# A change to a kernel

A Trainium2 kernel in Tile for eight cores. Each change is traced through the code before it is run; then its result is given, and at the end why.

## The inputs

From the reference program:

~~~python
kernel_name = 'mk_decoder_preln_d1_seqx_r8_a9c4f9'
~~~

The reference program's inputs, by name, type and shape, before any split over the cores:

~~~text
x: bfloat16 [32, 100, 256]
ctx_512: bfloat16 [32, 1444, 64]
L0_attn_Wq: bfloat16 [256, 256]
L0_attn_bq: bfloat16 [256]
L0_attn_Wk: bfloat16 [256, 256]
L0_attn_bk: bfloat16 [256]
L0_attn_Wv: bfloat16 [256, 256]
L0_attn_bv: bfloat16 [256]
L0_attn_Wg: bfloat16 [256, 256]
L0_attn_bg: bfloat16 [256]
L0_attn_Wo: bfloat16 [256, 256]
L0_attn_bo: bfloat16 [256]
L0_attn_gn_w: bfloat16 [256]
L0_attn_gn_b: bfloat16 [256]
L0_attn_decay: bfloat16 [16]
L0_xattn_Wq: bfloat16 [2048, 256]
L0_xattn_w_kc_q: bfloat16 [16, 128, 192]
L0_xattn_w_kc_kv: bfloat16 [16, 128, 64]
L0_xattn_W_qr: bfloat16 [16, 192, 64]
L0_xattn_W_kr: bfloat16 [16, 64, 64]
L0_xattn_Wo: bfloat16 [256, 2048]
L0_ffn_w1: bfloat16 [704, 256]
L0_ffn_w2: bfloat16 [704, 256]
L0_ffn_w3: bfloat16 [256, 704]
~~~

## The kernel

This version passes the check below. Lines that stand in the diff are not repeated here, as marked.

~~~python
import numpy as np
import ml_dtypes
import concourse.bass as bass
import concourse.tile as tile
from concourse import mybir
BF = mybir.dt.bfloat16
F32 = mybir.dt.float32
ALU = mybir.AluOpType
AF = mybir.ActivationFunctionType
AX = mybir.AxisListType
N_CORES = 8
B, S, E, H, HD = 4, 100, 256, 16, 16
K, DQ, R, DC, L = 128, 192, 64, 64, 1444
# ... lines 14 to 20 stand in the diff
    ax = ("core_a", "core_b", "hbm")
    return {
        "x": (ax, None, None),
        "ctx_512": (ax, None, None),
        "L0_xattn_Wo": (None, ax),
        "L0_xattn_w_kc_kv": (ax, None, None),
        "L0_ffn_w1": (ax, None),
        "L0_ffn_w2": (ax, None),
        "L0_ffn_w3": (None, ax),
    }
def _rope_tables(length, dim):
    inv = (1.0 / 10000.0 ** (np.arange(0, dim, 2, dtype=np.float32) / np.float32(dim))).astype(np.float32)
    f = np.arange(length, dtype=np.float32)[:, None] * inv[None, :]
    return np.repeat(np.sin(f), 2, axis=-1), np.repeat(np.cos(f), 2, axis=-1)
def _bf(a):
    return np.ascontiguousarray(a).astype(ml_dtypes.bfloat16)
# ... lines 37 to 45 stand in the diff
    cq = cos[:, q]
    sq = np.where((q < 96)[None], sin[:, far], -sin[:, far])
    qt = np.stack([cq, sq], 0).transpose(2, 0, 3, 1)
    sin, cos = _rope_tables(L, DC)
    sg = np.concatenate([-sin[:, :32], sin[:, 32:]], -1)
    kt = np.zeros((128, 2, LT, DC), np.float32)
    for n, t in enumerate((cos, sg)):
        kt[:, n, :LMAIN] = t[: 128 * LMAIN].reshape(128, LMAIN, DC)
        kt[:LTAIL, n, LMAIN] = t[128 * LMAIN:]
    c["c2"] = _bf(np.concatenate([qt.reshape(128, -1), kt.reshape(128, -1)], 1))
    return c
def kernel(tc, ins, outs):
    nc = tc.nc
    V, G, A, T, SY = nc.vector, nc.gpsimd, nc.scalar, nc.tensor, nc.sync
    out = outs[0]
    consts = {k: nc.inline_tensor(v, name="tab_" + k) for k, v in _constants().items()}
    import contextlib
    st = contextlib.ExitStack()
    with st:
        wp = st.enter_context(tc.sbuf_pool(name="wp", bufs=1))
        wk = st.enter_context(tc.sbuf_pool(name="wk", bufs=2))
        w1p = st.enter_context(tc.sbuf_pool(name="w1p", bufs=1))
        ms = st.enter_context(tc.psum_pool(name="ms", bufs=2))
        sc = st.enter_context(tc.psum_pool(name="sc", bufs=2))
        avp = st.enter_context(tc.psum_pool(name="avp", bufs=1))
        rot = [0]
        spread = [True]
        def psum(shape, dt=F32):
            n = int(np.prod(shape[1:]))
            rot[0] += 1
            if spread[0] and rot[0] % 2:
                t = sc.tile([128, 1024 if dt == F32 else 2048], dt, name="s", tag="s")
            else:
                t = ms.tile([128, 512 if dt == F32 else 1024], dt, name="mt", tag="mt")
            ap = t[0:shape[0], 0:n]
            if len(shape) == 3:
                ap = ap.rearrange("p (a b) -> p a b", a=shape[1])
            return ap
        def nat(key, t, sl):
# ... lines 85 to 126 stand in the diff
        SY.dma_start(out=wkv[:], in_=ins["L0_xattn_w_kc_kv"][:, :, :].rearrange("h k d -> k h d"))
        w12n = wp.tile([FP, 2, E], BF, name="w12n")
        SY.dma_start(out=w12n[:, 0, :], in_=ins["L0_ffn_w1"][:, :])
# ... lines 130 to 174 stand in the diff
            V.bn_aggr(out=mv[:], in_=stt[:])
# ... lines 176 to 182 stand in the diff
                T.transpose(p[:, k, :], src[:, k * 128:(k + 1) * 128], ident[0:S, 0:S])
            evac(eng, dst[:], p)
        wa = wp.tile([128, 2, 8, 3, 128], BF, name="wa", tag="t12")
        def prep_a():
            for g in range(8):
                ps = [psum([128, 2, DQ]) for _ in range(2)]
                for k in range(2):
                    for s_ in range(2):
                        for t in range(2):
                            T.matmul(ps[t][:, k, :], wxq[64 * t:64 * t + 64, g, s_, k * 128:(k + 1) * 128],
# ... lines 193 to 198 stand in the diff
            G.memset(wqb[0:64, :, :, :, 64:128].bitcast(F32), 0.0)
            G.memset(wqb[64:128, :, :, :, 0:64].bitcast(F32), 0.0)
            for t in range(2):
                o = 64 * t
# ... lines 203 to 216 stand in the diff
                for k in range(2):
                    T.transpose(p[:, t, k * 128:(k + 1) * 128], wxo[:, k, t * 128:(t + 1) * 128], ident)
            woT = wp.tile([128, 2, E], BF, name="woT")
            V.tensor_copy(out=woT[:], in_=p)
            p = psum([128, E])
            for t in range(2):
                T.matmul(p[64 * t:64 * t + 64, :], wkv[:, t, :], woT[:, t, :], start=True, stop=True)
            V.tensor_copy(out=pay[:, PM:PM + E], in_=p)
            p = psum([128, 4, FP], BF)
            for n in range(2):
                for k in range(2):
                    T.transpose(p[:, 2 * n + k, :], w12n[:, n, k * 128:(k + 1) * 128], ident[0:FP, 0:FP])
            V.tensor_copy(out=pay[:, P1:P1 + 4 * FP], in_=p.rearrange("p a b -> p (a b)"))
            p = psum([FP, 2, 128], BF)
            for k in range(2):
                T.transpose(p[:, k, :], w3n[:, k, :], ident)
            V.tensor_copy(out=pay[0:FP, P3:P3 + E], in_=p.rearrange("p a b -> p (a b)"))
# ... lines 234 to 239 stand in the diff
        def prep_ffn():
            gs = wp.tile([128, 3], F32, name="gs")
            V.tensor_reduce(out=gs[:], in_=gat[:, :, PS:PS + 6].bitcast(F32).rearrange("p r n -> p n r"), axis=AX.X, op=ALU.add)
            p = psum([128, 3])
            T.matmul(p, onesf[:], gs[:], start=True, stop=True)
            thr = wp.tile([128, 2, 3], F32, name="thr")
            V.tensor_scalar(out=thr[:, 0, :], in0=p, scalar1=1.0 / (FH * E), scalar2=FFN_EPS, op0=ALU.mult, op1=ALU.add)
            V.tensor_scalar(out=thr[:, 1, :], in0=thr[:, 0, :], scalar1=-0.5, scalar2=None, op0=ALU.mult)
            V.tensor_scalar(out=thr[:, 0, :], in0=thr[:, 0, :], scalar1=0.5, scalar2=None, op0=ALU.mult)
            for n, (o, w, np_) in enumerate(((P1, 176, 128), (P2, 176, 128), (P3, 256, FP))):
                src = gat[0:np_, :, o:o + w]
# ... lines 251 to 270 stand in the diff
                for c in range(4):
                    for k in range(2):
# ... lines 273 to 289 stand in the diff
            for i in range(4):
                pr = psum([S, 4, S])
                for c in range(4):
                    T.matmul(pr[:, c, :], qk[32 * i:32 * i + 32, 1, c, :], qk[32 * i:32 * i + 32, 0, c, :], start=True, stop=True)
                V.tensor_tensor(out=rd[:, 4 * i:4 * i + 4, :], in0=pr, in1=dmat[:, 4 * i:4 * i + 4, :], op=ALU.mult)
            pa = psum([S, H, HD + 1])
            for h in range(H):
# ... lines 297 to 305 stand in the diff
            V.tensor_tensor(out=sm[:, 3, :], in0=a[:, :, HD], in1=a[:, :, HD], op=ALU.mult)
            V.tensor_scalar(out=sm[:, 3, :], in0=sm[:, 3, :], scalar1=1.0, scalar2=LN_EPS, op0=ALU.max, op1=ALU.mult)
# ... lines 308 to 332 stand in the diff
            for m in range(6):
                p = psum([128, 4, S])
                for j in range(4):
                    g, c = divmod(4 * m + j, 3)
                    for k in range(2):
                        T.matmul(p[:, j, :], wa[:, k, g, c, :], xnT[:, k, :], start=(k == 0), stop=(k == 1))
                src = p
                if eng is A:
                    qb = wk.tile([128, 4, S], BF, name="qb")
                    A.copy(out=qb[:], in_=p)
                    src = qb[:]
                o = m % 3
                for u in range(2):
                    V.tensor_tensor(out=uv[:, u, 4 * m:4 * m + 4, :], in0=src, in1=qtab[:, u, o:o + 4, :], op=ALU.mult)
            qr = wk.tile([128, 2, 4, S], BF, name="qr")
            for m in range(2):
                p = psum([128, 4, S])
                for j in range(4):
                    g = 4 * m + j
                    for u in range(2):
                        for c in range(3):
                            T.matmul(p[:, j, :], wqb[:, u, g, c, :], uv[:, u, 3 * g + c, :], start=(u == 0 and c == 0), stop=(u == 1 and c == 2))
                evac(eng, qr[:, m], p)
            for m in range(2):
# ... lines 357 to 368 stand in the diff
            eng.tensor_tensor(out=t1[:], in0=ctn[:, b], in1=ktab[:, 0], op=ALU.mult)
            eng.tensor_tensor(out=t2[:, :, 0:32], in0=ctn[:, b, :, 32:64], in1=ktab[:, 1, :, 0:32], op=ALU.mult)
            eng.tensor_tensor(out=t2[:, :, 32:64], in0=ctn[:, b, :, 0:32], in1=ktab[:, 1, :, 32:64], op=ALU.mult)
            kd = w1p.tile([128, LT, 2, DC], BF, name="kd")
            eng.tensor_tensor(out=kd[:, :, 0, :], in0=t1[:], in1=t2[:], op=ALU.add)
            eng.tensor_copy(out=kd[:, :, 1, :], in_=kd[:, :, 0, :])
            eng.tensor_copy(out=kvr[:, b, :, 0:DC], in_=kd[:, :, 0, :])
            for g in range(2):
                p = psum([128, 6, 128], BF)
                for c in range(6):
# ... lines 379 to 434 stand in the diff
            V.tensor_tensor(out=x2[:, b, :], in0=po, in1=x1[:, b, :], op=ALU.add)
# ... lines 436 to 442 stand in the diff
            for hf in range(2):
                ps = []
                for w in range(2):
                    p = psum([FP, 4, S])
                    for c in range(4):
                        for k in range(2):
                            o = w * 176 + k * FP
                            T.matmul(p[:, c, :], tq[:, 4 * hf + c, o:o + FP], xnT[:, k, :], start=(k == 0), stop=(k == 1))
                    ps.append(p)
                th = wk.tile([FP, 4, S], F32, name="fth")
                A.activation(out=th[:], in_=ps[0], func=AF.Tanh, scale=-0.5)
                V.scalar_tensor_tensor(out=hid[:, 4 * hf:4 * hf + 4, :], in0=th[:], scalar=1.0, in1=ps[1], op0=ALU.add, op1=ALU.mult)
            po = psum([S, E])
# ... lines 456 to 479 stand in the diff
        ffn(0, V)
        cns[2] = attention(2)
# ... lines 482 to 489 stand in the diff
        ev2 = [wp.tile([S, 2, N_CORES, E], BF, name="ev%d" % i, tag=("t8", "t12")[i]) for i in range(2)]
        ev = [ev2[b // 2][:, b % 2] for b in range(B)]
        ov = out[:, :, :].rearrange("(r b) s e -> s r b e", b=B)
        with tc.collective(replica_groups=[list(range(8))], shared_outs=[e[:] for e in ev2], sems=B) as cc:
            for b in range(B):
                cc.remote_dma_broadcast_einops(ev[b], ys[b][:], remote_sem=cc.sems[b], repeat="R p f -> S p R f")
            for b in range(B):
                cc.wait_inc(cc.sems[b], 16, acquire=[ev[b]])
                SY.dma_start(out=ov[:, :, b, :], in_=ev[b])
~~~

## The check

Each version is built for the chip and then run in the instruction-level simulator with its race detector on. The run must end, and the outputs must be finite and agree with the reference within bounds. A version can fail by a data race, a semaphore race, a deadlock, NaN or inf, wrong values, a read of memory that it has not written, or a refusal by the build. The simulator fills memory that was never written with NaN and refuses most reads of bytes that still belong to an earlier tile. Tile gives a tile its slot at its first write; tiles of one tag take their slots in the order in which the code first writes them, while other ready work may be reordered; a deadlock over slots is found when the kernel is built.

## Change 1, to the kernel above

~~~diff
--- before.py
+++ after.py
@@ -14,7 +14,7 @@
 FH, FC, FP = 704, 8, 88
 LT, LMAIN, LTAIL = 12, 11, 36
 PM, P1, P2, P3, PS, PW = 0, 256, 432, 608, 864, 872
-NCH = 13
+NCH = 14
 LN_EPS = 1e-5
 FFN_EPS = 1e-8
 def input_shard_spec():
@@ -37,9 +37,11 @@
 def _constants():
     c = {}
     d = np.arange(S)[None, :] - np.arange(S)[:, None]
+    sel = np.zeros((128, 2 * S), np.float32)
+    sel[0, :S], sel[0, S:] = 1.0, 2.0
     dm = np.zeros((128, 2 * S), np.float32)
     dm[:S] = np.stack([np.maximum(d, 0), (d >= 0).astype(np.float32)], 1).reshape(S, 2 * S)
-    c["c1"] = _bf(np.concatenate([np.eye(128, dtype=np.float32), dm], 1))
+    c["c1"] = _bf(np.concatenate([np.eye(128, dtype=np.float32), dm, sel], 1))
     sin, cos = _rope_tables(S, DQ)
     q = 3 * (np.arange(128)[:, None] % 64) + np.arange(6)[None, :] % 3
     far = (q + 96) % DQ
@@ -85,42 +87,45 @@
             SY.dma_start(out=t[sl] if sl is not None else t[:], in_=ins["L0_attn_" + key][:, :].rearrange("(k p) n -> p k n", p=128))
         xt = wp.tile([S, B, E], BF, name="xt")
         SY.dma_start(out=xt[:, 0, :], in_=ins["x"][0])
-        c1 = wp.tile([128, 128 + 2 * S], BF, name="c1")
+        c1 = wp.tile([128, 128 + 4 * S], BF, name="c1")
         A.dma_start(out=c1[:], in_=consts["c1"][:, :])
         wqn = wp.tile([128, 2, E], BF, name="wqn")
         wkn = wp.tile([128, 2, E], BF, name="wkn")
+        brow = wp.tile([128, 7, E], BF, name="brow")
+        dec = wp.tile([S, H], BF, name="dec")
+        wvg = wp.tile([128, 2, 2 * E], BF, name="wvg")
         nat("Wq", wqn, None)
         A.dma_start(out=wkn[:], in_=ins["L0_attn_Wk"][:, :].rearrange("(k p) n -> p k n", p=128))
-        brow = wp.tile([128, 7, E], BF, name="brow")
-        dec = wp.tile([S, H], BF, name="dec")
-        G.dma_start(out=dec[:], in_=ins["L0_attn_decay"][None, :].to_broadcast([S, H]))
-        for n, key in enumerate(("bq", "bk", "bv", "bg", "bo", "gn_w", "gn_b")):
-            (A if n < 2 else G).dma_start(out=brow[:, n, :], in_=ins["L0_attn_" + key][None, :].to_broadcast([128, E]))
-        wvg = wp.tile([128, 2, 2 * E], BF, name="wvg")
         nat("Wv", wvg, (slice(None), slice(None), slice(0, E)))
         nat("Wg", wvg, (slice(None), slice(None), slice(E, 2 * E)))
-        wkq = wp.tile([128, 8, 2, DQ], BF, name="wkq")
-        SY.dma_start(out=wkq[:], in_=ins["L0_xattn_w_kc_q"][:, :, :].rearrange("(g t) (p s) q -> (t p) g (s q)", t=2, s=2))
+        for n, key in enumerate(("bq", "bk", "bv", "bg", "bo", "gn_w", "gn_b")):
+            if n == 2:
+                A.dma_start(out=dec[:], in_=ins["L0_attn_decay"][None, :].to_broadcast([S, H]))
+            A.dma_start(out=brow[:, n, :], in_=ins["L0_attn_" + key][None, :].to_broadcast([128, E]))
+        wkq = wp.tile([128, 8, 2, DQ], BF, name="wkq", tag="t6")
         wxq = wp.tile([128, 8, 2, E], BF, name="wxq", tag="t8")
+        wkqv = ins["L0_xattn_w_kc_q"][:, :, :].rearrange("(g t) (p s) q -> (t p) g (s q)", t=2, s=2)
         wxqv = ins["L0_xattn_Wq"][:, :].rearrange("(g p s) n -> p g (s n)", g=8, s=2)
         for hh in range(2):
+            SY.dma_start(out=wkq[:, 4 * hh:4 * hh + 4].rearrange("p g s n -> p g (s n)"), in_=wkqv[:, 4 * hh:4 * hh + 4])
             SY.dma_start(out=wxq[:, 4 * hh:4 * hh + 4].rearrange("p g s n -> p g (s n)"), in_=wxqv[:, 4 * hh:4 * hh + 4])
         won = wp.tile([128, 2, E], BF, name="won")
         nat("Wo", won, None)
         wqc = wp.tile([128, 8, 3, 64], BF, name="wqc")
         SY.dma_start(out=wqc[:].rearrange("p g t r -> p g (t r)"), in_=ins["L0_xattn_W_qr"][:, :, :].rearrange("(g t) (p s) r -> (t p) g (s r)", t=2, s=3))
+        ctn = wp.tile([128, B, LT, DC], BF, name="ctn")
+        V.memset(ctn[:, :, LMAIN, :], 0.0)
         c2 = wp.tile([128, 12 * S + 2 * LT * DC], BF, name="c2")
         SY.dma_start(out=c2[:], in_=consts["c2"][:, :])
+        SY.dma_start(out=ctn[:, 0:1, 0:LMAIN, :], in_=ins["ctx_512"][0:1, 0:128 * LMAIN, :].rearrange("b (p c) d -> p b c d", p=128))
+        SY.dma_start(out=ctn[0:LTAIL, :, LMAIN, :], in_=ins["ctx_512"][:, 128 * LMAIN:, :].rearrange("b p d -> p b d"))
         wkrn = wp.tile([128, 8, 128], BF, name="wkrn")
-        G.memset(wkrn[:].bitcast(F32), 0.0)
+        V.memset(wkrn[:].bitcast(F32), 0.0)
         wkr = ins["L0_xattn_W_kr"][:, :, :].rearrange("(p t) d r -> t d p r", t=2)
         SY.dma_start(out=wkrn[0:64, :, 0:64], in_=wkr[0])
         SY.dma_start(out=wkrn[64:128, :, 64:128], in_=wkr[1])
-        ctn = wp.tile([128, B, LT, DC], BF, name="ctn")
-        G.memset(ctn[:, :, LMAIN, :], 0.0)
-        SY.dma_start(out=ctn[:, 0:1, 0:LMAIN, :], in_=ins["ctx_512"][0:1, 0:128 * LMAIN, :].rearrange("b (p c) d -> p b c d", p=128))
-        SY.dma_start(out=ctn[0:LTAIL, :, LMAIN, :], in_=ins["ctx_512"][:, 128 * LMAIN:, :].rearrange("b p d -> p b d"))
         SY.dma_start(out=xt[:, 1:, :], in_=ins["x"][1:].rearrange("b s e -> s b e"))
+        SY.dma_start(out=ctn[:, 1:, 0:LMAIN, :], in_=ins["ctx_512"][1:, 0:128 * LMAIN, :].rearrange("b (p c) d -> p b c d", p=128))
         wxo = wp.tile([128, 2, 256], BF, name="wxo")
         SY.dma_start(out=wxo[:], in_=ins["L0_xattn_Wo"][:, :].rearrange("(k p) n -> p k n", p=128))
         wkv = wp.tile([128, 2, DC], BF, name="wkv")
@@ -130,45 +135,51 @@
         SY.dma_start(out=w12n[:, 1, :], in_=ins["L0_ffn_w2"][:, :])
         w3n = wp.tile([128, 2, FP], BF, name="w3n")
         SY.dma_start(out=w3n[:], in_=ins["L0_ffn_w3"][:, :].rearrange("(k p) n -> p k n", p=128))
-        SY.dma_start(out=ctn[:, 1:, 0:LMAIN, :], in_=ins["ctx_512"][1:, 0:128 * LMAIN, :].rearrange("b (p c) d -> p b c d", p=128))
         ident = c1[:, 0:128]
-        dtab = c1[0:S, 128:].rearrange("p (a b) -> p a b", a=2)
+        dtab = c1[0:S, 128:128 + 2 * S].rearrange("p (a b) -> p a b", a=2)
+        sel1 = c1[:, 128 + 2 * S:128 + 3 * S]
+        sel2 = c1[:, 128 + 3 * S:128 + 4 * S]
         qtab = c2[:, 0:12 * S].rearrange("p (u c s) -> p u c s", u=2, c=6)
         ktab = c2[:, 12 * S:].rearrange("p (u c d) -> p u c d", u=2, c=LT)
         mhalf = wp.tile([128, H], F32, name="mhalf")
         G.memset(mhalf[:], -0.5)
         onesf = wp.tile([128, 128], F32, name="onesf")
-        G.memset(onesf[:], 1.0)
+        x1 = wp.tile([S, B, E], F32, name="x1")
+        v1 = [wp.tile([S, H, HD + 1], BF, name="v1_%d" % b) for b in range(B)]
+        V.memset(v1[0][:, :, HD:], 1.0)
+        qz = [wp.tile([128, 2, 8, S], BF, name="qz%d" % b) for b in range(B)]
         wpad = wp.tile([128, 2, 2, 16, 32], BF, name="wpad")
-        V.memset(wpad[:].bitcast(F32), 0.0)
-        bpad = wp.tile([128, 2, 16, 32], BF, name="bpad")
-        V.memset(bpad[:].bitcast(F32), 0.0)
-        for n, w in enumerate((wqn, wkn)):
-            wv_ = w[:].rearrange("p k (h d) -> p k h d", d=16)
-            bv_ = brow[:, n, :].rearrange("p (h d) -> p h d", d=16)
-            scl = 0.25 if n == 0 else 1.0
-            V.tensor_scalar(out=wpad[:, n, :, :, 0:16], in0=wv_, scalar1=scl, scalar2=None, op0=ALU.mult)
-            V.tensor_scalar(out=bpad[:, n, :, 0:16], in0=bv_, scalar1=scl, scalar2=None, op0=ALU.mult)
-        bt = psum([128, 8, 128], BF)
-        for n in range(2):
-            for c in range(4):
-                T.transpose(bt[:, n * 4 + c, :], bpad[:, n, 4 * c:4 * c + 4, :].rearrange("p h d -> p (h d)"), ident)
+        bpad = wp.tile([128, 2, 16, 32], BF, name="bpad", tag="t2")
         bcol = wp.tile([128, 8], F32, name="bcol")
-        V.tensor_copy(out=bcol[:], in_=bt[:, :, 0])
         dmat = wp.tile([S, H, S], BF, name="dmat")
         darg = wp.tile([S, H, S], F32, name="darg", tag="t10")
-        decv = dec[:].rearrange("p (c i) -> p i c", c=4)
-        for i in range(4):
-            G.tensor_tensor(out=darg[:, 4 * i:4 * i + 4], in0=dtab[:, 0:1, :].to_broadcast([S, 4, S]),
-                            in1=decv[:, i, :].unsqueeze(2).to_broadcast([S, 4, S]), op=ALU.mult)
-        A.activation(out=dmat[:], in_=darg[:], func=AF.Exp)
-        V.tensor_tensor(out=dmat[:], in0=dmat[:], in1=dtab[:, 1:2, :].to_broadcast([S, H, S]), op=ALU.mult)
+        def prep_r():
+            V.memset(wpad[:].bitcast(F32), 0.0)
+            V.memset(bpad[:].bitcast(F32), 0.0)
+            for n, w in enumerate((wqn, wkn)):
+                wv_ = w[:].rearrange("p k (h d) -> p k h d", d=16)
+                bv_ = brow[:, n, :].rearrange("p (h d) -> p h d", d=16)
+                scl = 0.25 if n == 0 else 1.0
+                V.tensor_scalar(out=wpad[:, n, :, :, 0:16], in0=wv_, scalar1=scl, scalar2=None, op0=ALU.mult)
+                V.tensor_scalar(out=bpad[:, n, :, 0:16], in0=bv_, scalar1=scl, scalar2=None, op0=ALU.mult)
+            bt = psum([128, 8, 128], BF)
+            for n in range(2):
+                for c in range(4):
+                    T.transpose(bt[:, n * 4 + c, :], bpad[:, n, 4 * c:4 * c + 4, :].rearrange("p h d -> p (h d)"), ident)
+            V.tensor_copy(out=bcol[:], in_=bt[:, :, 0])
+        def prep_d():
+            decv = dec[:].rearrange("p (c i) -> p i c", c=4)
+            for i in range(4):
+                V.tensor_tensor(out=darg[:, 4 * i:4 * i + 4], in0=dtab[:, 0:1, :].to_broadcast([S, 4, S]),
+                                in1=decv[:, i, :].unsqueeze(2).to_broadcast([S, 4, S]), op=ALU.mult)
+            A.activation(out=dmat[:], in_=darg[:], func=AF.Exp)
+            V.tensor_tensor(out=dmat[:], in0=dmat[:], in1=dtab[:, 1:2, :].to_broadcast([S, H, S]), op=ALU.mult)
         def evac(eng, out, in_):
             if eng is A:
                 A.copy(out=out, in_=in_)
             else:
                 eng.tensor_copy(out=out, in_=in_)
-        def layernorm(src, dst):
+        def layernorm(src, dst, eng=None):
             stt = wk.tile([S, 6], F32, name="st6")
             V.bn_stats(out=stt[:], in_=src)
             mv = wk.tile([S, 2], F32, name="mv")
@@ -176,7 +187,7 @@
             rs = wk.tile([S, 2], F32, name="rs")
             V.tensor_scalar(out=rs[:, 0:1], in0=mv[:, 1:2], scalar1=LN_EPS, scalar2=None, op0=ALU.add)
             G.tensor_tensor(out=rs[:, 1:2], in0=rs[:, 0:1], in1=mhalf[0:S, 0:1], op=ALU.pow)
-            V.tensor_scalar(out=dst, in0=src, scalar1=mv[:, 0:1], scalar2=rs[:, 1:2], op0=ALU.subtract, op1=ALU.mult)
+            (eng or V).tensor_scalar(out=dst, in0=src, scalar1=mv[:, 0:1], scalar2=rs[:, 1:2], op0=ALU.subtract, op1=ALU.mult)
         def transpose_tok(src, dst, eng):
             p = psum([128, 2, S], BF)
             for k in range(2):
@@ -193,6 +204,15 @@
                                      wkq[64 * t:64 * t + 64, g, s_, :], start=(s_ == 0), stop=(s_ == 1))
                 for t in range(2):
                     A.copy(out=wa[:, :, g, :, 64 * t:64 * t + 64], in_=ps[t].rearrange("p k (q s) -> p k s q", s=3))
+        def rsqrt(y, v, tmp):
+            I32 = mybir.dt.int32
+            V.tensor_scalar(out=tmp.bitcast(I32), in0=v.bitcast(I32), scalar1=1, scalar2=None, op0=ALU.logical_shift_right)
+            V.tensor_scalar(out=y.bitcast(I32), in0=tmp.bitcast(I32), scalar1=-1, scalar2=0x5f3759df, op0=ALU.mult, op1=ALU.add)
+            V.tensor_scalar(out=v, in0=v, scalar1=-0.5, scalar2=None, op0=ALU.mult)
+            for _ in range(2):
+                V.tensor_tensor(out=tmp, in0=y, in1=y, op=ALU.mult)
+                V.tensor_tensor(out=tmp, in0=tmp, in1=v, op=ALU.mult)
+                V.scalar_tensor_tensor(out=y, in0=tmp, scalar=1.5, in1=y, op0=ALU.add, op1=ALU.mult)
         wkrT = wp.tile([128, 8, 128], BF, name="wkrT")
         wqb = wp.tile([128, 2, 8, 3, 128], BF, name="wqb")
         def prep_q():
@@ -203,14 +223,14 @@
                 V.tensor_copy(out=wqb[o:o + 64, 0, :, :, o:o + 64], in_=wqc[o:o + 64])
                 for hf in range(2):
                     d0, s0 = o + 32 * hf, o + 32 * (1 - hf)
-                    V.tensor_copy(out=wqb[d0:d0 + 32, 1, :, :, o:o + 64], in_=wqc[s0:s0 + 32])
+                    G.tensor_copy(out=wqb[d0:d0 + 32, 1, :, :, o:o + 64], in_=wqc[s0:s0 + 32])
             p = psum([128, 8, 128], BF)
             for i in range(8):
                 T.transpose(p[:, i, :], wkrn[:, i, :], ident)
             V.tensor_copy(out=wkrT[:], in_=p)
         gat = wp.tile([128, 8, PW], BF, name="gat")
         def prep_shared():
-            pay = wp.tile([128, PW], BF, name="pay")
+            pay = wp.tile([128, PW], BF, name="pay", tag="t2")
             G.memset(pay[:].bitcast(F32), 0.0)
             p = psum([128, 2, E], BF)
             for t in range(2):
@@ -234,6 +254,7 @@
             psf = pay[:, PS:PS + 6].bitcast(F32)
             V.tensor_reduce(out=psf[0:FP, 0:2], in_=w12n[:], axis=AX.X, op=ALU.add, apply_absolute_value=True)
             V.tensor_reduce(out=psf[:, 2:3], in_=w3n[:].rearrange("p c n -> p (c n)"), axis=AX.X, op=ALU.add, apply_absolute_value=True)
+            G.memset(onesf[:], 1.0)
             with tc.collective(replica_groups=[list(range(8))], shared_outs=[gat[:]], sems=1) as cc:
                 cc.remote_dma_broadcast_einops(gat[:].bitcast(mybir.dt.int32), pay[:].bitcast(mybir.dt.int32), remote_sem=cc.sems[0], repeat="R p f -> S p R f")
                 cc.wait_inc(cc.sems[0], 16, acquire=[gat[:]])
@@ -251,20 +272,14 @@
                 dst = tq[0:np_, :, o - P1:o - P1 + w]
                 V.tensor_scalar(out=dst, in0=src, scalar1=thr[0:np_, 0, n:n + 1], scalar2=None, op0=ALU.is_gt)
                 V.tensor_scalar(out=src, in0=src, scalar1=thr[0:np_, 1, n:n + 1], scalar2=None, op0=ALU.is_lt)
-                G.tensor_tensor(out=dst, in0=src, in1=dst, op=ALU.subtract)
+                for r in range(0, 8, 2):
+                    G.tensor_tensor(out=dst[:, r:r + 2], in0=src[:, r:r + 2], in1=dst[:, r:r + 2], op=ALU.subtract)
         tq = wp.tile([128, 8, PS - P1], BF, name="tq", tag="t10")
-        x1 = wp.tile([S, B, E], F32, name="x1")
-        x2 = x1
-        v1 = [wp.tile([S, H, HD + 1], BF, name="v1_%d" % b) for b in range(B)]
-        for b in range(B):
-            G.memset(v1[b][:, :, HD:], 1.0)
-        qpT = wp.tile([128, 8, B * S], BF, name="qpT")
-        def retention(b, eng):
+        def retention_a(b, eng):
             xn = wk.tile([S, E], BF, name="xn")
-            layernorm(xt[:, b, :], xn[:])
+            layernorm(xt[:, b, :], xn[:], G if b else V)
             xnT = wk.tile([128, 2, S], BF, name="xnT")
             transpose_tok(xn, xnT, eng)
-            G.tensor_tensor(out=x1[:, b, :], in0=xt[:, b, :], in1=brow[0:S, 4, :], op=ALU.add)
             qk = wk.tile([128, 2, 4, S], BF, name="qk")
             for t in range(2):
                 p = psum([128, 4, S])
@@ -273,17 +288,16 @@
                         T.matmul(p[:, c, :], wpad[:, t, k, 4 * c:4 * c + 4, :].rearrange("p h d -> p (h d)"), xnT[:, k, :], start=(k == 0), stop=(k == 1))
                 V.tensor_tensor(out=qk[:, t], in0=p, in1=bcol[:, t * 4:t * 4 + 4].unsqueeze(2).to_broadcast([128, 4, S]), op=ALU.add)
             p = psum([S, 2, E])
+            pf = p.rearrange("p a b -> p (a b)")
             for k in range(2):
-                T.matmul(p.rearrange("p a b -> p (a b)"), xnT[:, k, :], wvg[:, k, :], start=(k == 0), stop=(k == 1))
-            V.tensor_tensor(out=v1[b][:, :, 0:HD], in0=p[:, 0, :].rearrange("p (h d) -> p h d", d=HD),
-                            in1=brow[0:S, 2, :].rearrange("p (h d) -> p h d", d=HD), op=ALU.add)
-            z = w1p.tile([S, E], F32, name="z")
-            V.tensor_tensor(out=z[:], in0=p[:, 1, :], in1=brow[0:S, 3, :], op=ALU.add)
+                T.matmul(pf, xnT[:, k, :], wvg[:, k, :], start=(k == 0), stop=False)
+            T.matmul(pf, sel1, brow[:, 2:4, :].rearrange("p a b -> p (a b)"), start=False, stop=True)
+            evac(eng, v1[b][:, :, 0:HD], p[:, 0, :].rearrange("p (h d) -> p h d", d=HD))
             th = w1p.tile([S, E], F32, name="th")
-            A.activation(out=th[:], in_=z[:], func=AF.Tanh, scale=0.5)
-            sl = w1p.tile([S, E], F32, name="sl")
-            V.scalar_tensor_tensor(out=sl[:], in0=th[:], scalar=1.0, in1=z[:], op0=ALU.add, op1=ALU.mult)
-            gwb = w1p.tile([S, 2, E], F32, name="gwb")
+            A.activation(out=th[:], in_=p[:, 1, :], func=AF.Tanh, scale=0.5)
+            sl = w1p.tile([S, E], BF, name="sl")
+            V.scalar_tensor_tensor(out=sl[:], in0=th[:], scalar=1.0, in1=p[:, 1, :], op0=ALU.add, op1=ALU.mult)
+            gwb = w1p.tile([S, 2, E], BF, name="gwb")
             for u in range(2):
                 G.tensor_tensor(out=gwb[:, u, :], in0=sl[:], in1=brow[0:S, 5 + u, :], op=ALU.mult)
             rd = wk.tile([S, H, S], BF, name="rd")
@@ -297,9 +311,12 @@
                 c, i = divmod(h, 4)
                 T.matmul(pa[:, h, :], rd[:, 4 * i + c, :], v1[b][:, h, :], start=True, stop=True)
             a = w1p.tile([S, H, HD + 1], F32, name="a")
-            V.tensor_copy(out=a[:], in_=pa)
+            evac(eng, a[:], pa)
+            return a, gwb
+        def retention_b(b, eng, a, gwb):
             av = a[:, :, 0:HD]
-            sm = wk.tile([S, 6, H], F32, name="sm")
+            sm = wk.tile([S, 8, H], F32, name="sm")
+            rsb = wk.tile([S, H], BF, name="rsb")
             sq = w1p.tile([S, H, HD], F32, name="sq")
             G.tensor_tensor(out=sq[:], in0=av, in1=av, op=ALU.mult)
             V.tensor_reduce(out=sm[:, 0, :], in_=av, axis=AX.X, op=ALU.add)
@@ -308,25 +325,27 @@
             V.tensor_scalar(out=sm[:, 0, :], in0=sm[:, 0, :], scalar1=1.0 / HD, scalar2=None, op0=ALU.mult)
             V.tensor_tensor(out=sm[:, 2, :], in0=sm[:, 0, :], in1=sm[:, 0, :], op=ALU.mult)
             V.tensor_tensor(out=sm[:, 3, :], in0=sm[:, 3, :], in1=sm[:, 2, :], op=ALU.subtract)
+            t1 = w1p.tile([S, H, HD], BF, name="t1")
+            t1f = t1[:].rearrange("p h d -> p (h d)")
+            V.tensor_tensor(out=t1[:], in0=av, in1=sm[:, 0, :].unsqueeze(2).to_broadcast([S, H, HD]), op=ALU.subtract)
             V.tensor_reduce(out=sm[:, 1, :], in_=sq[:], axis=AX.X, op=ALU.add)
             V.scalar_tensor_tensor(out=sm[:, 4, :], in0=sm[:, 1, :], scalar=1.0 / HD, in1=sm[:, 3, :], op0=ALU.mult, op1=ALU.add)
-            G.tensor_tensor(out=sm[:, 5, :], in0=sm[:, 4, :], in1=mhalf[0:S, :], op=ALU.pow)
-            t1 = w1p.tile([S, H, HD], F32, name="t1")
-            t1f = t1[:].rearrange("p h d -> p (h d)")
-            V.tensor_tensor(out=t1[:], in0=av, in1=sm[:, 0, :].unsqueeze(2).to_broadcast([S, H, HD]), op=ALU.subtract)
+            rsqrt(sm[:, 5, :], sm[:, 4, :], sm[:, 6, :])
+            V.tensor_copy(out=rsb[:], in_=sm[:, 5, :])
             V.tensor_tensor(out=t1f, in0=t1f, in1=gwb[:, 0, :], op=ALU.mult)
-            V.tensor_tensor(out=t1[:], in0=t1[:], in1=sm[:, 5, :].unsqueeze(2).to_broadcast([S, H, HD]), op=ALU.mult)
+            V.tensor_tensor(out=t1[:], in0=t1[:], in1=rsb[:].unsqueeze(2).to_broadcast([S, H, HD]), op=ALU.mult)
             gg = wk.tile([S, E], BF, name="gg")
             V.tensor_tensor(out=gg[:], in0=t1f, in1=gwb[:, 1, :], op=ALU.add)
             ggT = wk.tile([128, 2, S], BF, name="ggT")
             transpose_tok(gg, ggT, eng)
             po = psum([S, E])
             for k in range(2):
-                T.matmul(po, ggT[:, k, :], won[:, k, :], start=(k == 0), stop=(k == 1))
-            V.scalar_tensor_tensor(out=x1[:, b, :], in0=po, scalar=0.5, in1=x1[:, b, :], op0=ALU.mult, op1=ALU.add)
+                T.matmul(po, ggT[:, k, :], won[:, k, :], start=(k == 0), stop=False)
+            T.matmul(po, sel2, brow[:, 4, :], start=False, stop=True)
+            V.scalar_tensor_tensor(out=x1[:, b, :], in0=po, scalar=0.5, in1=xt[:, b, :], op0=ALU.mult, op1=ALU.add)
         def queries(b, eng):
             xn = wk.tile([S, E], BF, name="xn")
-            layernorm(x1[:, b, :], xn[:])
+            layernorm(x1[:, b, :], xn[:], G if b else V)
             xnT = wk.tile([128, 2, S], BF, name="xnT")
             transpose_tok(xn, xnT, eng)
             uv = w1p.tile([128, 2, 24, S], BF, name="uv")
@@ -357,12 +376,20 @@
                 p = psum([128, 4, S])
                 for j in range(4):
                     T.matmul(p[:, j, :], wkrT[:, 4 * m + j, :], qr[:, m, j, :], start=True, stop=True)
-                evac(V, qpT[:, 4 * m:4 * m + 4, b * S:(b + 1) * S], p)
+                for t in range(2):
+                    h = slice(64 * t, 64 * t + 64)
+                    evac(eng if t else V, qz[b][h, t, 4 * m:4 * m + 4, :], p[h])
         kvr = wp.tile([128, B, LT, DC + 1], BF, name="kvr")
-        G.memset(kvr[:, :, 0:LMAIN, DC:], 1.0)
-        G.memset(kvr[:, :, LMAIN, DC:], 0.0)
-        G.memset(kvr[0:LTAIL, :, LMAIN, DC:], 1.0)
         kvT = wp.tile([128, B, LT, 128], BF, name="kvT")
+        def prep_k():
+            for b in range(B):
+                for t in range(2):
+                    G.memset(qz[b][64 * (1 - t):64 * (1 - t) + 64, t].bitcast(F32), 0.0)
+            G.memset(kvr[:, :, 0:LMAIN, DC:], 1.0)
+            G.memset(kvr[:, :, LMAIN, DC:], 0.0)
+            G.memset(kvr[0:LTAIL, :, LMAIN, DC:], 1.0)
+            for b in range(1, B):
+                G.memset(v1[b][:, :, HD:], 1.0)
         def context(b, eng):
             t1 = w1p.tile([128, LT, DC], BF, name="kt1")
             t2 = w1p.tile([128, LT, DC], BF, name="kt2")
@@ -379,56 +406,53 @@
                     T.transpose(p[:, c, :], kd[:, g * 6 + c].rearrange("p a d -> p (a d)"), ident)
                 V.tensor_copy(out=kvT[:, b, 6 * g:6 * g + 6, :], in_=p)
         NP = 3
-        pts = [wp.tile([128, NCH * 128], BF, name="pt%d" % i) for i in range(NP)]
-        for t in pts:
-            G.memset(t[:, H * S:], 1.0)
+        pts = [wp.tile([128, 2, 800], BF, name="pt%d" % i) for i in range(NP)]
+        zc = wp.tile([128, B, NCH], F32, name="zc")
+        zb = wp.tile([128, B, NCH], F32, name="zb")
         pcount = [0]
+        def normalise(b, av):
+            zr = wk.tile([128, NCH], F32, name="zr")
+            cn = wk.tile([128, NCH, DC], BF, name="cn")
+            for bk in range(2):
+                a3 = av[:, bk, 0:455].rearrange("p (j d) -> p j d", d=65)
+                j = slice(7 * bk, 7 * bk + 7)
+                V.tensor_copy(out=zc[:, b, j], in_=a3[:, :, 64])
+                V.reciprocal(out=zr[:, j], in_=zc[:, b, j])
+                V.tensor_tensor(out=cn[:, j, :], in0=a3[:, :, 0:64], in1=zr[:, j].unsqueeze(2).to_broadcast([128, 7, DC]), op=ALU.mult)
+            return cn
         def attention(b):
             av = avp.tile([128, 2, 512], F32, name="av")
             pend = []
             def flush(lt, pt):
                 for j in range(NCH):
                     bk, o = divmod(j, 7)
-                    T.matmul(av[:, bk, o * 65:o * 65 + 65], pt[:, j * 128:(j + 1) * 128], kvr[:, b, lt, :],
+                    c = min(128 * (j // 2), 672)
+                    T.matmul(av[:, bk, o * 65:o * 65 + 65], pt[:, j % 2, c:c + 128], kvr[:, b, lt, :],
                              start=(lt == 0 and o == 0), stop=(lt == LT - 1), skip_group_check=True)
             for lt in range(LT):
                 pt = pts[pcount[0] % NP]
                 pcount[0] += 1
-                ptv = pt[:, 0:H * S].rearrange("p (t f n) -> p t f n", t=2, f=2)
+                ptv = pt[:].rearrange("p t (f n) -> p t f n", f=2)
                 for hf in range(2):
                     s = sc.tile([128, 1024], F32, name="s", tag="s")
                     for t in range(2):
-                        T.matmul(s[:, 512 * t:512 * t + 400], kvT[64 * t:64 * t + 64, b, lt, :],
-                                 qpT[64 * t:64 * t + 64, 4 * hf:4 * hf + 4, b * S:(b + 1) * S], start=True, stop=True)
+                        T.matmul(s[:, 512 * t:512 * t + 400], kvT[:, b, lt, :], qz[b][:, t, 4 * hf:4 * hf + 4, :], start=True, stop=True)
                     A.activation(out=ptv[:, :, hf, :], in_=s[:].rearrange("p (t n) -> p t n", t=2)[:, :, 0:400], func=AF.Exp)
                 pend.append((lt, pt))
                 if len(pend) > 1:
                     flush(*pend.pop(0))
             while pend:
                 flush(*pend.pop(0))
-            zr = wk.tile([128, NCH], F32, name="zr")
-            cn = wk.tile([128, NCH, DC], BF, name="cn")
-            for bk, n in ((0, 7), (1, 6)):
-                a3 = av[:, bk, 0:n * 65].rearrange("p (j d) -> p j d", d=65)
-                V.reciprocal(out=zr[:, 7 * bk:7 * bk + n], in_=a3[:, :, 64])
-                V.tensor_tensor(out=cn[:, 7 * bk:7 * bk + n, :], in0=a3[:, :, 0:64],
-                                in1=zr[:, 7 * bk:7 * bk + n].unsqueeze(2).to_broadcast([128, n, DC]), op=ALU.mult)
-            return cn
+            return normalise(b, av)
+        x2 = wp.tile([S, B, E], F32, name="x2", tag="t6")
         def project(b, cn, eng):
             ct = w1p.tile([128, 8, S], BF, name="ct")
-            pa = psum([64, 8, 128], BF)
-            for j in range(8):
-                T.transpose(pa[:, j, :], cn[:, j, :], ident)
-            pb = psum([64, 5, 128], BF)
-            for j in range(5):
-                T.transpose(pb[:, j, :], cn[:, 8 + j, :], ident)
-            fa = pa.rearrange("p a b -> p (a b)")
-            fb = pb.rearrange("p a b -> p (a b)")
-            ce = ct[0:64].rearrange("p a b -> p (a b)")
-            co = ct[64:128].rearrange("p a b -> p (a b)")
-            evac(eng, ce, fa[:, 0:800])
-            evac(V, co[:, 0:224], fa[:, 800:1024])
-            evac(V, co[:, 224:800], fb[:, 0:576])
+            p = psum([128, 7, 128], BF)
+            for i in range(7):
+                T.transpose(p[:, i, :], cn[:, 2 * i:2 * i + 2, :].rearrange("p a d -> p (a d)"), ident)
+            cf = ct[:].rearrange("p a b -> p (a b)")
+            evac(V, cf[:, 0:768], p[:, 0:6, :].rearrange("p a b -> p (a b)"))
+            evac(eng, cf[:, 768:800], p[:, 6, 96:128])
             po = psum([S, E])
             for p in range(8):
                 T.matmul(po, ct[:, p, :], gat[:, p, PM:PM + E], start=(p == 0), stop=(p == 7))
@@ -436,7 +460,7 @@
         ys = [wp.tile([S, E], BF, name="y%d" % b) for b in range(B)]
         def ffn(b, eng):
             xn = wk.tile([S, E], BF, name="xn")
-            layernorm(x2[:, b, :], xn[:])
+            layernorm(x2[:, b, :], xn[:], G if b < 3 else V)
             xnT = wk.tile([128, 2, S], BF, name="xnT")
             transpose_tok(xn, xnT, eng)
             hid = wk.tile([FP, FC, S], BF, name="hid")
@@ -456,24 +480,29 @@
             for c in range(FC):
                 T.matmul(po, hid[:, c, :], tq[0:FP, c, P3 - P1:P3 - P1 + E], start=(c == 0), stop=(c == FC - 1))
             V.scalar_tensor_tensor(out=ys[b][:], in0=po, scalar=0.5, in1=x2[:, b, :], op0=ALU.mult, op1=ALU.add)
-        retention(0, A)
+        prep_r()
+        r0 = retention_a(0, A)
+        prep_d()
         prep_a()
+        retention_b(0, A, *r0)
         prep_q()
+        prep_k()
         context(0, V)
         queries(0, A)
-        retention(1, A)
+        r1 = retention_a(1, V)
         spread[0] = False
         cns = {}
+        retention_b(1, V, *r1)
         queries(1, V)
         context(1, G)
-        retention(2, V)
         cns[0] = attention(0)
         prep_shared()
+        retention_b(2, V, *retention_a(2, V))
         queries(2, V)
         context(2, G)
-        retention(3, V)
         prep_ffn()
         cns[1] = attention(1)
+        retention_b(3, V, *retention_a(3, V))
         project(0, cns[0], V)
         queries(3, V)
         context(3, G)
@@ -482,8 +511,8 @@
         project(1, cns[1], V)
         ffn(1, V)
         project(2, cns[2], V)
+        ffn(2, V)
         cns[3] = attention(3)
-        ffn(2, V)
         spread[0] = True
         project(3, cns[3], A)
         ffn(3, A)
~~~

### Trace

1. The diff, hunk by hunk.
- `NCH` goes 13 to 14. `c1` gains `sel` (two blocks of S columns).
- Loads are reordered. `wkq` takes tag `t6` and loads in halves. Memsets of `wkrn` and `ctn` move to V. `dec` and `brow` load on the A queue.
- `bpad` takes tag `t2`. Setup moves into `prep_r` (`wpad`, `bpad`, `bcol`) and `prep_d` (`darg`, `dmat`). `qz[b]` replaces `qpT`.
- `layernorm` gains an engine. `rsqrt` is new. `pay` takes tag `t2`. The `onesf` memset moves. The `prep_ffn` subtract is split.
- `retention` splits into `retention_a` and `retention_b`, with biases added by matmuls against `sel1` and `sel2`.
- `prep_k` gathers memsets. `pts` become `[128, 2, 800]`. `zc`, `zb` and `normalise` are new. `x2` gets its own tile on `t6`. `project` uses 7 transposes. The call order changes.

2. `c1` is 128 + 200 + 200 = 528 columns, equal to `128 + 4 * S`. `dtab` takes 128:328, `sel1` 328:428 and `sel2` 428:528. Row 0 holds 1.0 in `sel1` and 2.0 in `sel2`. All of `brow` is written by seven DMAs, so `T.matmul(pf, sel1, brow[:, 2:4, :]...)` adds row 0 of bv and bg over 512 columns, one bank. For bo, 2.0 times the later `scalar=0.5` gives 1.0. The biases agree.

3. Do the shared tags overlap in life? `bpad` (2048 B) is last read by the transposes in `prep_r`, and `pay` is first written in `prep_shared`. `wkq` (6144 B) is last read in `prep_a`, and `x2` (4096 B) is first written in `project(0)`. `darg` is last read by the Exp in `prep_d`, and `tq` comes in `prep_ffn`. Each later tile follows the last reader in code order, so no cycle over slots arises.

4. Space grows by 6400 B for `qz`, 400 for `c1` and 448 for `zc`/`zb`, plus small growth of `sm`, `rsb` and `cn`. It shrinks by about 3 KB in `z`, `sl`, `gwb` and `t1`, by 1744 for `pay`, and by 384 in `pts`. A sum over visible tiles is near 205.7 KB against about 212,800 B. That leaves more than 6 KB after small padding.

5. `flush` with NCH = 14: j = 0 gives bank 0, offset 0, window 0:128 of t = 0. j = 7 gives bank 1, offset 0, t = 1, c = 384. j = 13 gives bank 1, offset 390 to 455, c = min(768, 672) = 672, window 672:800. The start flag is set at j = 0 and j = 7 only, at lt = 0, so each bank's bits are cleared once before its other groups overwrite; the Trainium skill's PSUM page describes this as one of the working idioms. All 800 columns of each `pt` half are written by the two `hf` activations.

6. `project`: transpose i takes chunks 2i and 2i+1, so partitions 0-63 are t = 0 and 64-127 are t = 1. Columns 0:768 come from i = 0..5. Columns 768:800 come from `p[:, 6, 96:128]`, which is 672+96 = 768 onward. This matches `ct`. The PSUM tile holds 7*128*2 = 1792 B, inside a bank.

7. `qz`: `prep_k` zeros half 1-t of slice t, and `queries` writes half t from `p[h]`. Both halves are written before `attention(0)`. `kvT` carries the keys in both halves because `kd` is duplicated, so contracting over 128 rows adds only zeros.

8. `rsqrt`: y starts from the integer trick. The fp32 rounding of a number near 1.6e9 is at most some 64 units, small in the mantissa. v becomes -0.5v, then y = (y²·v + 1.5)·y twice, which is Newton's step. `sm` has 8 rows, and indices 4, 5 and 6 are in range.

9. Who writes each moved tile before its first read? `v1[0]` column HD is set by V at setup, and `v1[1..3]` in `prep_k` before `retention_a(1, V)`. `onesf` is written in `prep_shared` before `prep_ffn`. `wpad` and `bcol` are written in `prep_r`, ahead of `retention_a(0, A)`. `kvr` ones are set in `prep_k`, before `attention(0)`.

10. `dmat` is the remaining one. Its writers are now only in `prep_d`: `A.activation(out=dmat[:], in_=darg[:], func=AF.Exp)` and the V multiply after it. Its reader is `V.tensor_tensor(out=rd[:, 4 * i:4 * i + 4, :], in0=pr, in1=dmat[:, 4 * i:4 * i + 4, :], op=ALU.mult)`. Which half holds this reader?

11. The hunk puts `return a, gwb` and `def retention_b` after `evac(eng, a[:], pa)`. `rd` and the `pa` matmuls stand before that, so the reader is in `retention_a`. The calls are `prep_r()`, `r0 = retention_a(0, A)`, `prep_d()`, `prep_a()`. The functions run eagerly at these calls, so four reads of `dmat` are traced before any write to it exists.

12. Could reordering by the scheduler repair this? Dependencies follow access history in code order: a read traced first gets no edge from a later write. Instead the later Exp must wait on the earlier reads as write after read. At i = 0 the read covers `dmat[:, 0:4, :]`, 100 partitions by 400 elements, with nothing written and no slot given by a first write. `dmat` has a fresh name and no tag, and no other printed line fills it. In the old code the Exp and the mask multiply stood at setup, before `retention(0, A)`; moving them removed that read-after-write edge.

13. The rest: `cn` has two slots, and `attention(2)` follows `project(0)` while `attention(3)` follows `project(2)`. `a` and `gwb` have one slot each, and `retention_b(0)` is called before `retention_a(1)`. `zb` is never touched. The G `layernorm` form reads only SBUF. None of these fails earlier.

14. Weighing: the `dmat` read before its write is certain on every schedule. It would spread NaN into `rd` and `a` if allowed to run, but the read of unwritten tile memory itself is met first. The forecast is a failure as a read of memory never written, at the first `rd` multiply of sequence 0.

Verdict before the run: it reads memory that it has not written, or goes out of bounds (chance of passing: 4 in 100).

### Result

The version read memory that it had not written, or went out of bounds.

~~~text
concourse.bass_interp.WorkerFailure: Worker process crashed during simulation: 1 (exit code 1), 2 (exit code 1), 3 (exit code 1), 4 (exit code 1), 5 (exit code 1), 6 (exit code 1), 7 (exit code 1), 8 (exit code 1)
Worker 1 raised RuntimeError: Attempt to read data for sbuf tensor dmat_180 (id: 38) accessed memory that's uninitialized
(The other workers' errors are in this exception's `raised`, and on stderr.)
~~~

## Trying a fix

Steps 10 to 12 found this fault. The message's "sbuf tensor dmat_180 (id: 38)" is `dmat`, read uninitialized in `retention_a` before its fill in `prep_d`; workers 1 to 8 all crashed. The repair has to trace `prep_d()` before `retention_a(0, A)`, which covers all its readers.

~~~diff
--- before.py
+++ after.py
@@ -482,6 +482,6 @@
             V.scalar_tensor_tensor(out=ys[b][:], in0=po, scalar=0.5, in1=x2[:, b, :], op0=ALU.mult, op1=ALU.add)
         prep_r()
+        prep_d()
         r0 = retention_a(0, A)
-        prep_d()
         prep_a()
         retention_b(0, A, *r0)
~~~

The Exp and the mask multiply now precede every `rd` multiply in program order, so each read of `dmat` waits for its write. `prep_d` needs only `dec`, `dtab` and `darg`, all available by then, and takes no PSUM tile, so space and slot order stay as they were. The risk left is a second fault that the crash hid, such as the integer steps of `rsqrt`; the trace's check of these looks sound. Chance of passing: 86 in 100.

The patched version passed the check.

The run confirms that `dmat` was the fault and that nothing behind it fails the check; it does not test the integer steps of `rsqrt` alone, and the patched version was not run on a chip. The patch cures the fault. It gives up only the place of `prep_d()` behind `retention_a(0, A)` in program order. A call inside `retention_a`, for b = 0 and before the `rd` multiply, would serve too.

## Why change 1 failed

The deciding rule comes from Tile's dependencies by access history: a read depends only on writes traced before it, in the order in which the calls run. Before the change the Exp and the mask multiply stood in the setup code, ahead of the first call of `retention`, and that place was the protection.

The first of the four reads of sequence 0 likely stopped the simulator, since its message names no instruction. A chip would be harmed too (not run): the multiply would take whatever SBUF held as decay weights, giving wrong values for sequence 0.

The trace in hindsight. The forecast was right, and by the real cause; steps 10 to 12 decided it. Recounted, the read at i = 0 is 4 × 100 = 400 elements on 100 partitions, and the `qz` growth is 6400 B. Step 4's total is too low: the printed tiles sum to about 208,400 B (about 156,600 in `wp`, 29,400 in the two slots of `wk`, 22,500 in `w1p`), which leaves about 4,400 B under about 212,800 B, not more than 6 KB. The slip did not touch the verdict. Since the failure came from the simulator, the build had accepted the space and the slots. The patched version, which differs only in the call order, shows that `rsqrt`, the 14 windows and the bias matmuls stay within the check together.

To carry over. When setup code is wrapped in functions and the calls are reordered, list for each tile the call that first writes it and the call that first reads it, and confirm that the writing call runs first, wherever the functions are defined; Tile does not supply an edge from a write traced later.
